# A change to a kernel

A Trainium2 kernel in raw Bass. Each change is traced through the code before it is run; then its result is given, and at the end why.

## The inputs

From the reference program:

~~~python
kernel_name = 'mk_xattn_ffn_d2_seqx_r4_d5cd06'
~~~

The reference program's inputs, by name, type and shape:

~~~text
x: float32 [2, 1024, 256]
ctx_768: float32 [2, 77, 192]
L0_xattn_Wq: float32 [256, 512]
L0_xattn_Wk: float32 [192, 512]
L0_xattn_Wv: float32 [192, 512]
L0_xattn_Wo: float32 [512, 256]
L0_xattn_bo: float32 [256]
L0_ffn_q_w: float32 [256, 256]
L0_ffn_q_b: float32 [256]
L0_ffn_k_w: float32 [256, 128]
L0_ffn_k_b: float32 [128]
L0_ffn_v_w: float32 [256, 128]
L0_ffn_v_b: float32 [128]
L0_ffn_o_w: float32 [256, 256]
L0_ffn_o_b: float32 [256]
L0_ffn_router_w: float32 [256, 8]
L0_ffn_router_b: float32 [8]
L0_ffn_w1: float32 [8, 256, 512]
L0_ffn_b1: float32 [8, 512]
L0_ffn_w2: float32 [8, 512, 256]
L0_ffn_b2: float32 [8, 256]
L1_xattn_Wq: float32 [256, 256]
L1_xattn_bq: float32 [256]
L1_xattn_Wkv: float32 [512, 192]
L1_xattn_bkv: float32 [512]
L1_xattn_Wo: float32 [256, 256]
L1_xattn_bo: float32 [256]
L1_ffn_ln1_g: float32 [256]
L1_ffn_ln1_b: float32 [256]
L1_ffn_w1: float32 [1024, 256]
L1_ffn_b1: float32 [1024]
L1_ffn_ln2_g: float32 [1024]
L1_ffn_ln2_b: float32 [1024]
L1_ffn_w2: float32 [256, 1024]
L1_ffn_b2: float32 [256]
~~~

## The kernel

This version passes the check below. Parts that the changes do not touch are left out, as marked.

~~~python
from contextlib import ExitStack
import concourse.bass as bass
import numpy as np
from concourse import mybir
F32 = mybir.dt.float32
F32R = mybir.dt.float32r
BF16 = mybir.dt.bfloat16
U32 = mybir.dt.uint32
ALU = mybir.AluOpType
ACT = mybir.ActivationFunctionType
AX = mybir.AxisListType
P = 128
BATCH, SEQ, DIM = 2, 1024, 256
TILES = BATCH * SEQ // P
PAIRS = TILES // 2
TILES_PER_BATCH = SEQ // P
KD = DIM // P
CTX, CDIM = 77, 192
# ... lines 19 to 21 left out
HJ = GH * CTX
HALF = HJ // 2
HJT = (HJ + P - 1) // P
HJR = HJ - (HJT - 1) * P
class Scope:
    def __init__(self, nc, ctx, tag):
        self.nc, self.ctx, self.tag, self.sems = nc, ctx, tag, []
        ctx.callback(self.clear)
    def sb(self, name, shape, dt=F32):
        return self.ctx.enter_context(self.nc.sbuf_tensor(f"{self.tag}_{name}", shape, dt))
    def ps(self, name, shape, dt=F32):
        return self.ctx.enter_context(self.nc.psum_tensor(f"{self.tag}_{name}", shape, dt))
    def sem(self, name):
        self.sems.append(self.nc.alloc_semaphore(f"{self.tag}_{name}"))
        return self.sems[-1]
# ... lines 37 to 39 left out
LEAD = 3
def has(t):
    return t + 1 + LEAD
def two_ago(t):
    return t - 1 + LEAD
def one_ago(t):
# ... lines 46 to 51 stand in the diff
    head = (lag + 1) // 2
    for i in range(2 * head):
# ... lines 54 to 67 left out
def phase_xattn0(nc, X, stats, prefetch, set_up, ident, x_loaded, x, ctxT, WqT, Wk, Wv, Wo, bo, mask2, identd):
    with ExitStack() as ctx:
        m = Scope(nc, ctx, "xa0")
        R = 4
# ... lines 72 to 76 left out
        wo = m.sb("wo", [P, R, DIM])
        bo_sb = m.sb("bo", [P, DIM])
        mask = m.sb("mask", [P, 2])
        kblk = m.sb("kblk", [P, BATCH, R, pair])
        vblk = m.sb("vblk", [P, BATCH, R, HJ])
        G = m.sb("G", [P, BATCH, KD, HJ])
        U = m.sb("U", [P, BATCH, HJT, DIM])
# ... lines 84 to 93 left out
        ps_x = m.ps("ps_x", [P, 512])
        ps_s = m.ps("ps_s", [P, 2, 2, 512])
        ps_p = m.ps("ps_p", [P, 2, 512])
        ps_o = m.ps("ps_o", [P, 512])
        kv_in, w_in, bo_in, zeroed = m.sem("kv_in"), m.sem("w_in"), m.sem("bo_in"), m.sem("zeroed")
        prep_pe, prep_dve, prep_act = m.sem("prep_pe"), m.sem("prep_dve"), m.sem("prep_act")
# ... lines 100 to 102 left out
        exped, summed, inverted, weighted = m.sem("exped"), m.sem("summed"), m.sem("inverted"), m.sem("weighted")
        pturned, pT_in, projected = m.sem("pturned"), m.sem("pT_in"), m.sem("projected")
        biased, added, s_next = m.sem("biased"), m.sem("added"), m.sem("s_next")
        KV_LOADS, LOADS, BO_LOADS = 7, 3, 2
# ... lines 107 to 112 stand in the diff
            for k, (at, rows) in enumerate(((0, P), (P, C2))):
                sp.dma_start(ctx_sb[0:rows, k, :], ctxT[at:at + rows, :]).then_inc(kv_in, 16)
                sp.dma_start(wk[0:rows, k, :], Wk[at:at + rows, :]).then_inc(kv_in, 16)
                sp.dma_start(wv[0:rows, k, :], Wv[at:at + rows, :]).then_inc(kv_in, 16)
# ... lines 117 to 125 left out
        def _(pe):
# ... lines 127 to 135 left out
            for b in range(BATCH):
                for k in range(KD):
                    n = b * KD + k
                    pe.wait_ge(prep_dve, 1)
                    pe.wait_ge(prep_dve, 2)
                    if n >= 2:
                        pe.wait_ge(prep_act, n - 1)
                    for r in range(R):
                        mm = pe.matmul(ps_s[:, n % 2, r // 2, (r % 2) * pair:(r % 2 + 1) * pair],
# ... lines 145 to 165 stand in the diff
                    pe.wait_ge(shifted, two_ago(t))
                    for half in range(2):
# ... lines 168 to 172 left out
                if live(i):
                    t = i
                    pe.wait_ge(normed, has(t))
                    pe.wait_ge(xT_in, one_ago(t))
# ... lines 177 to 182 stand in the diff
                    pe.wait_ge(pT_in, one_ago(t))
                    for j in range(HJT):
                        rows = U_rows(j)
                        mm = pe.transpose(ps_p[0:rows, j // 4, (j % 4) * P:(j % 4 + 1) * P],
                                          pr[:, s, j * P:j * P + rows], ident[:, :])
                    mm.then_inc(pturned, 1)
                if live(i - 4):
# ... lines 190 to 192 left out
                    for j in range(HJT):
                        rows = U_rows(j)
# ... lines 195 to 263 left out
        def _(pool):
# ... lines 265 to 268 left out
            def turn(i, par):
# ... lines 270 to 273 left out
                if live(i - 2):
# ... lines 275 to 277 left out
                    pool.tensor_tensor(v, v, rc[:, s, :].unsqueeze(2).to_broadcast([P, GH, CTX]),
                                       ALU.mult).then_inc(weighted, 1)
            turns(pool, LAG, turn)
        @block.scalar
        def _(act):
            for n in range(BATCH * KD):
# ... lines 284 to 294 stand in the diff
                act.sem_inc(s, LEAD)
            def turn(i, par):
                if live(i):
                    t = i
                    act.wait_ge(turned, has(t))
# ... lines 300 to 305 stand in the diff
                    act.wait_ge(projected, two_ago(t))
                    act.activation(pT[:, s, 0:4, :].rearrange("p k n -> p (k n)"), ps_p[:, 0, :], ACT.Copy)
                    act.activation(pT[0:HJR, s, 4, :], ps_p[0:HJR, 1, 0:P], ACT.Copy).then_inc(pT_in, 1)
# ... lines 309 to 313 left out
HEADS, HD = 16, 8
GROUP = 4
GROUPS = BATCH * HEADS // GROUP
GROWS = GROUP * HD
PARTS = 3
# ... lines 319 to 321 left out
CHUNK = 512
CHUNKS = BATCH * SEQ // CHUNK
# ... lines 324 to 334 left out
        for n, (dst, value) in enumerate(((self.q[64:MAXROW, :, :, :].bitcast(F32), 0.0),
                                          (self.k[64:MAXROW, :, :, :].bitcast(F32), 0.0),
                                          (self.k[MAXROW:MAXROW + PARTS, :, :, :].bitcast(F32), two_minus_ones),
                                          (self.v[:, :, :, :, :], 0.0), (self.v[:, :, :, :, HD:HD + 1], 1.0))):
# ... lines 339 to 342 left out
        rows = bass.ds(g * GROWS, GROWS)
# ... lines 344 to 354 left out
        self.w_in = m.sem("w_in")
        self.loads = 7
    def load(self, sp, Wq, Wk, Wv, qb, kb, vb):
        for n, src in enumerate((Wq, Wk, Wv)):
# ... lines 359 to 363 left out
def phase_qkv(nc, X, stats, W, ident, identb, B, qkd):
    with ExitStack() as ctx:
        m = Scope(nc, ctx, "qkv")
        V = B.V
        w, qb_sb, kb_sb, vb_sb, w_in = W.w, W.qb, W.kb, W.vb, W.w_in
# ... lines 369 to 372 left out
        full = m.sb("full", [P, 2, 2, CHUNK])
        part = m.sb("part", [P, 2, 2, PARTS, CHUNK], BF16)
        ps_x = m.ps("ps_x", [P, KD, CHUNK])
# ... lines 376 to 381 left out
        residual, stored = m.sem("residual"), [m.sem(f"stored{n}") for n in range(2)]
        LOADS = W.loads
        STORES = 2
        scale = float(HD) ** -0.5
# ... lines 386 to 529 left out
        ps_o = m.ps("ps_o", [P, 2, 512])
# ... lines 531 to 728 left out
EXPERTS, FF = 8, 512
FT = FF // P
CT = CHUNK // P
def f32(ap):
    return ap.bitcast(F32)
# ... lines 734 to 750 stand in the diff
    with ExitStack() as ctx:
        m = Scope(nc, ctx, "moe")
        mla_hi, mla_lo = m.sb("mla_hi", [P, KD, BATCH * SEQ], F32R), m.sb("mla_lo", [P, KD, BATCH * SEQ], F32R)
        acc = m.sb("acc", [P, TILES, DIM])
        ow_sb, ob_sb, rw_sb, rb_sb, iota_sb, b2_sb, w_in = R.ow, R.ob, R.rw, R.rb, R.iota, R.b2, R.w_in
        logit = m.sb("logit", [P, TILES, EXPERTS])
# ... lines 757 to 759 left out
        big = m.sb("big", [P, TILES])
        pair = m.sb("pair", [P, TILES, 2])
        first = m.sb("first", [P, TILES, EXPERTS])
# ... lines 763 to 766 left out
        b1_sb = m.sb("b1", [P, 2, FT])
        one = m.sb("one", [P, KD])
        g = m.sb("g", [P, 2, FT, CHUNK])
# ... lines 770 to 786 stand in the diff
        W_LEAD, HID_LEAD, OUT_LEAD, ADD_LEAD = 2 * SPLITS, 2 * FT, CHUNKS * CT + 1, CT
        EPAIRS = EXPERTS // 2
# ... lines 789 to 794 left out
        def _(sp):
            def sums(c):
                s, b, at = c % 2, c // 2, (c % 2) * CHUNK
# ... lines 798 to 818 left out
        def _(pool):
# ... lines 820 to 826 stand in the diff
                    e = i * 2 + s
                    pool.wait_ge(raw_in[s], 48 * (i + 1))
                    pool.wait_ge(out_made, OUT_LEAD + (e - 1) * CHUNKS * CT)
# ... lines 830 to 839 left out
        def _(pe):
            pe.sem_inc(out_made, OUT_LEAD)
            def project(c):
# ... lines 843 to 848 left out
                mm.then_inc(mla_made, 1)
            def route(c):
                s = c % 2
# ... lines 852 to 861 stand in the diff
            for c in range(CHUNKS):
# ... lines 863 to 868 stand in the diff
                    at = slice(c * CHUNK, (c + 1) * CHUNK)
                    for i, (w, x) in enumerate(((w1_hi, mla_hi), (w1_lo, mla_hi), (w1_hi, mla_lo))):
                        for k in range(KD):
                            mm = pe.matmul(ps_h[f][:, :], w[:, s, k, f * P:(f + 1) * P], x[:, k, at],
                                           start=i == 0 and k == 0, stop=i == 2 and k == KD - 1)
                    mm.then_inc(hid_made, 1)
            def output(n, s, sg):
                pe.wait_ge(lo_made, (n + 1) * FT)
                for t in range(CT):
                    pe.wait_ge(out_added, n * CT + t + 1)
                    for i, (x, w) in enumerate(((g_hi, w2_hi), (g_lo, w2_hi), (g_hi, w2_lo))):
                        for f in range(FT):
                            mm = pe.matmul(ps_o[t][:, 0:DIM], x[:, sg, f, t * P:(t + 1) * P], w[:, s, f, :],
# ... lines 882 to 890 stand in the diff
                    if more or j + 1 < 2 * CHUNKS:
                        if (j + 1) % CHUNKS == 0:
                            pe.wait_ge(w_ready, W_LEAD + (e0 + (j + 1) // CHUNKS + 1) * SPLITS)
                        hidden(n + 1, (j + 1) // CHUNKS % 2, (j + 1) % CHUNKS, (j + 1) % 2)
                    output(n, j // CHUNKS, j % 2)
            expert_pairs(pe, run)
        @block.scalar
# ... lines 898 to 912 stand in the diff
            act.wait_ge(routed, CHUNKS)
            with act.Fori(0, EPAIRS) as i:
                for j in range(2 * CHUNKS):
# ... lines 916 to 922 left out
        def _(dve):
# ... lines 924 to 931 left out
            dve.wait_ge(w_in, 16 * LOADS)
            divide(1)
            for c in range(CHUNKS):
# ... lines 935 to 959 stand in the diff
            linked(dve.reciprocal(big[:, :], big[:, :]))
            linked(dve.tensor_tensor(logit[:, :, :], logit[:, :, :], big[:, :].unsqueeze(2).to_broadcast(wide), ALU.mult))
            for t in range(TILES):
                dve.max(top[:, t, :], logit[:, t, :]).then_inc(chain, 1)
# ... lines 964 to 975 left out
            for n, dst in ((0, first), (1, combine)):
                dve.tensor_tensor(dst[:, :, :], iota_sb[:, :].unsqueeze(1).to_broadcast(wide),
                                  indexf[:, :, n].unsqueeze(2).to_broadcast(wide), ALU.is_equal).then_inc(placed, 1)
                dve.wait_ge(placed, n + 1)
                linked(dve.tensor_tensor(dst[:, :, :], dst[:, :, :], pair[:, :, n].unsqueeze(2).to_broadcast(wide),
# ... lines 981 to 987 stand in the diff
                    dve.tensor_tensor(g_lo[:, sg, f, :], g[:, sg, f, :], f32(g_hi[:, sg, f, :]), ALU.subtract).then_inc(lo_made, 1)
            def add(n, e, c, last):
                weight = [combine[:, c * CT + t, bass.ds(e, 1)] for t in range(CT)]
# ... lines 991 to 1019 left out
GROUPS1 = 2
# ... lines 1021 to 1023 left out
        self.wq, self.wk, self.wv, self.wo = (m.sb(n, [P, 2, DIM]) for n in ("wq", "wk", "wv", "wo"))
# ... lines 1025 to 1027 left out
        self.w_in = m.sem("w_in")
        self.loads = 14
    def load(self, sp, ctxT, Wq, Wk, Wv, Wo, bq, bk, bv, bo, mask8):
        for k, (at, rows) in enumerate(((0, P), (P, C2))):
            for dst, src in ((self.ctx, ctxT), (self.wk, Wk), (self.wv, Wv)):
                sp.dma_start(dst[0:rows, k, :], src[at:at + rows, :]).then_inc(self.w_in, 16)
        for dst, src in ((self.bq, bq), (self.bk, bk), (self.bv, bv), (self.mask, mask8)):
            sp.dma_start(dst[:, :], src).then_inc(self.w_in, 16)
        for dst, src in ((self.wq, Wq), (self.wo, Wo)):
# ... lines 1037 to 1039 left out
def phase_xattn1(nc, X, stats, W, prefetch, ident):
    with ExitStack() as ctx:
        m = Scope(nc, ctx, "xa1")
        ctx_sb, wq, wk, wv, wo, mask, w_in = W.ctx, W.wq, W.wk, W.wv, W.wo, W.mask, W.w_in
        bq_sb, bk_sb, bv_sb, bo_sb = W.bq, W.bk, W.bv, W.bo
        kblk = m.sb("kblk", [P, BATCH, GROUPS1, HJ])
        vT = m.sb("vT", [P, BATCH, GROUPS1, HJ])
        vblk = m.sb("vblk", [P, BATCH, GROUPS1, HJT, P])
# ... lines 1048 to 1056 left out
        ps_x = m.ps("ps_x", [P, 512])
        ps_s = m.ps("ps_s", [P, GROUPS1, 2, 512])
        ps_p = m.ps("ps_p", [P, 2, 512])
        ps_o = m.ps("ps_o", [P, 512])
        prep_pe, prep_dve, prep_act = m.sem("prep_pe"), m.sem("prep_dve"), m.sem("prep_act")
# ... lines 1062 to 1065 left out
        scored, maxed, shifted, exped, summed, inverted, weighted, pturned, pT_in = (
            [m.sem(f"{n}{g}") for g in range(GROUPS1)] for n in pairs)
        s_next = m.sem("s_next")
        attended, aT_in, projected, biased, added = (m.sem("attended"), m.sem("aT_in"), m.sem("projected"),
                                                     m.sem("biased"), m.sem("added"))
        LOADS = W.loads
        LAG = 5
        def rows_of(i):
            return P if i < HJT - 1 else HJR
# ... lines 1075 to 1079 left out
        def _(pe):
            pe.wait_ge(w_in, 16 * LOADS)
            for n, w in enumerate((wk, wv)):
                for g in range(GROUPS1):
                    for k, rows in enumerate((P, C2)):
# ... lines 1085 to 1103 stand in the diff
                pe.wait_ge(weighted[g], has(t))
                pe.wait_ge(pT_in[1 - g], one_ago(t) if g == 0 else has(t))
                for j in range(HJT):
                    rows = rows_of(j)
# ... lines 1108 to 1110 left out
            def turn(i, par):
# ... lines 1112 to 1138 left out
                if live(i):
                    t = i
                    pe.wait_ge(xT_in, has(t))
                    for g in range(GROUPS1):
                        for k in range(KD):
# ... lines 1144 to 1149 stand in the diff
                    pe.wait_ge(added, one_ago(t))
                    for g in range(GROUPS1):
                        for j in range(HJT):
                            rows = rows_of(j)
# ... lines 1154 to 1156 left out
            turns(pe, LAG, turn)
        @block.vector
# ... lines 1159 to 1165 stand in the diff
                        dve.scalar_tensor_tensor(
                            out=dst[:, b, g, :].rearrange("p (h j) -> p h j", h=GH),
# ... lines 1168 to 1173 stand in the diff
                if live(i):
                    t = i
                    dve.wait_ge(turned, two_ago(t))
# ... lines 1177 to 1182 stand in the diff
                        dve.wait_ge(exped[g], has(t))
                        dve.wait_ge(weighted[g], two_ago(t))
                        dve.tensor_reduce(sm[:, s, g, :], pr[:, s, g, :].rearrange("p (h j) -> p h j", j=CTX), AX.X,
                                          ALU.add).then_inc(summed[g], 1)
                        dve.wait_ge(summed[g], has(t))
                        dve.reciprocal(rc[:, s, g, :], sm[:, s, g, :]).then_inc(inverted[g], 1)
                for g in range(GROUPS1):
                    if live(i - 1):
                        t, s = i - 1, 1 - par
                        dve.wait_ge(scored[g], has(t))
                        src = ps_s[:, g, :, 0:HALF].rearrange("p a (h j) -> p a h j", j=CTX)
# ... lines 1194 to 1213 left out
        def _(pool):
# ... lines 1215 to 1217 left out
            def turn(i, par):
# ... lines 1219 to 1225 left out
                if live(i - 1):
# ... lines 1227 to 1229 left out
                    pool.tensor_tensor(X[:, x, :], X[:, x, :], bo_sb[:, :], ALU.add).then_inc(biased, 1)
            turns(pool, LAG, turn)
        @block.scalar
# ... lines 1233 to 1245 stand in the diff
                act.wait_ge(pturned[g], has(t))
                act.wait_ge(attended, two_ago(t))
                act.activation(pT[:, s, g, 0:4, :].rearrange("p k n -> p (k n)"), ps_p[:, 0, :], ACT.Copy)
                act.activation(pT[0:HJR, s, g, 4, :], ps_p[0:HJR, 1, 0:P], ACT.Copy).then_inc(pT_in[g], 1)
# ... lines 1250 to 1252 left out
            def turn(i, par):
# ... lines 1254 to 1272 left out
                if live(i):
                    t = i
                    act.wait_ge(queried, has(t))
# ... lines 1276 to 1281 stand in the diff
POOL_B1 = 512
POOL_LN = 768
ROUND = 12582912.0
# ... lines 1285 to 1288 left out
        self.b2, self.g1, self.n1 = m.sb("b2", [P, DIM]), m.sb("g1", [P, DIM]), m.sb("n1", [P, DIM])
        self.w_in, self.v_in = m.sem("w_in"), m.sem("v_in")
        self.vloads = 12
    def load(self, sp, w1T, w2T, b1, b2, g1, n1, g2, n2):
        for n, (src, k) in enumerate(((w1T, KD), (w2T, KH))):
            sp.dma_start(self.raw[:, n, :].rearrange("p (k n) -> p k n", k=k),
                         src.rearrange("(k p) n -> p k n", p=P)).then_inc(self.w_in, 16)
        for dst, src in ((self.g1, g1), (self.n1, n1), (self.b1, b1), (self.g2, g2), (self.n2, n2), (self.b2, b2)):
            for n in range(2):
                sp.dma_start(dst[64 * n:64 * (n + 1), :], src.partition_broadcast(64)).then_inc(self.v_in, 16)
def phase_ffn(nc, X, stats, W, ident, identb, out):
    with ExitStack() as ctx:
        m = Scope(nc, ctx, "ffn")
        raw, w_in, v_in = W.raw, W.w_in, W.v_in
        b1_sb, g2_sb, n2_sb, b2_sb, g1_sb, n1_sb = W.b1, W.g2, W.n2, W.b2, W.g1, W.n1
# ... lines 1304 to 1307 left out
        wsum, wmean, winv, wfac = m.sb("wsum", [P, 2]), m.sb("wmean", [P, 2]), m.sb("winv", [P, 2]), m.sb("wfac", [P, 2])
# ... lines 1309 to 1319 left out
        amax, ainv, fac = m.sb("amax", [P, TILES]), m.sb("ainv", [P, TILES]), m.sb("fac", [P, TILES])
        ps_t = m.ps("ps_t", [P, 2, 1024], BF16)
        ps_y = m.ps("ps_y", [P, 2, HID])
# ... lines 1323 to 1328 left out
        first = {n: m.sem(f"first_{n}") for n in names + ("gelued", "y_full", "y_rest")}
        second = {n: m.sem(f"second_{n}") for n in names}
        biased, stored, rest_ln = m.sem("biased"), m.sem("stored"), m.sem("rest_ln")
# ... lines 1332 to 1352 left out
                        pool.wait_ge(sems["centred"], has(t))
                        pool.tensor_tensor(zs, zs, gain[:, 0:width], ALU.mult).then_inc(sems["gained"], 1)
                        pool.wait_ge(sems["gained"], has(t))
                        pool.wait_ge(sems["rounded"], two_ago(t))
                        pool.tensor_tensor(h[:, par, 0:width], zs, shift[:, 0:width], ALU.add).then_inc(sems["quant"], 1)
# ... lines 1358 to 1377 left out
                        pe.wait_ge(sems["rounded"], has(t))
# ... lines 1379 to 1385 left out
                        pe.wait_ge(sems["used"], two_ago(t))
# ... lines 1387 to 1391 left out
                        mm.then_inc(sems["made"], 1)
# ... lines 1393 to 1397 left out
        def _(dve):
# ... lines 1399 to 1416 left out
            for sems in (first, second):
                dve.sem_inc(sems["scaled"], LEAD)
# ... lines 1419 to 1460 stand in the diff
                dve.bn_aggr(mv2[:, t, :], stats2[:, t, :]).then_inc(s_stats2, 1)
            dve.wait_ge(s_stats2, 3 * TILES)
            dve.tensor_scalar(root2[:, :], mv2[:, :, 1], EPS, None, ALU.add).then_inc(s_var2, 1)
            dve.wait_ge(s_root2, 1)
            dve.reciprocal(rstd2[:, :], root2[:, :]).then_inc(s_rstd2, 1)
# ... lines 1466 to 1480 stand in the diff
            act.wait_ge(w_in, 32)
# ... lines 1482 to 1485 left out
            for sems in (first, second):
                for n in ("centred", "rounded", "qT_in"):
                    act.sem_inc(sems[n], LEAD)
            for n in ("used", "gelued"):
# ... lines 1490 to 1505 stand in the diff
                        act.wait_ge(sems["made"], two_ago(t))
                        act.activation(qT[:, s, 0:width], ps_t[:, s, 0:width], ACT.Copy).then_inc(sems["qT_in"], 1)
                    if gelu and live(i - 4):
                        t, s = i - 4, par
                        act.wait_ge(sems["made"], has(t))
                        act.wait_ge(sems["gelued"], two_ago(t))
                        act.activation(y[:, s, :], ps_y[:, s, :], ACT.Identity, scale=fac[:, bass.ds(t, 1)]).then_inc(sems["used"], 1)
# ... lines 1513 to 1515 left out
                        act.wait_ge(sems["y_rest"], has(t))
                        act.activation(G[:, t, :], y[:, s, :], ACT.Gelu).then_inc(sems["gelued"], 1)
# ... lines 1518 to 1524 left out
def program(nc, a, out):
    with ExitStack() as ctx:
        X = ctx.enter_context(nc.sbuf_tensor("X", [P, TILES, DIM], F32))
        stats = ctx.enter_context(nc.sbuf_tensor("stats", [P, TILES, 6], F32))
        ident = ctx.enter_context(nc.sbuf_tensor("ident", [P, P], F32))
# ... lines 1530 to 1534 left out
        with ExitStack() as last:
            R, C = RouterWeights(Scope(nc, last, "rw")), CrossWeights(Scope(nc, last, "xaw"))
            with ExitStack() as attn:
                W, B = QkvWeights(Scope(nc, attn, "qkvw")), AttentionBuffers(Scope(nc, attn, "attn"))
# ... lines 1539 to 1554 left out
def layout(inputs):
# ... lines 1556 to 1561 left out
    a = {
# ... lines 1563 to 1566 left out
        "ident": np.eye(P, dtype=np.float32),
        "Wq": by_dimension(g["L0_ffn_q_w"].reshape(DIM, HEADS, 2 * HD)[:, :, :HD]),
        "qb": by_dimension(g["L0_ffn_q_b"].reshape(1, HEADS, 2 * HD)[:, :, :HD]).T,
# ... lines 1570 to 1576 stand in the diff
        "Wk1": kv1[:, 0].reshape(DIM, CDIM).T, "Wv1": kv1[:, 1].reshape(DIM, CDIM).T,
        "bq1": g["L1_xattn_bq"].reshape(GROUPS1, P).T, "bo1": g["L1_xattn_bo"],
        "bk1": bkv1[:, 0].reshape(GROUPS1, P).T, "bv1": bkv1[:, 1].reshape(GROUPS1, P).T,
# ... lines 1580 to 1596 left out
~~~

## The check

Each version is built for the chip and then run in the instruction-level simulator with its race detector on. The run must end, and the outputs must be finite and agree with the reference within bounds. A version can fail by a data race, a semaphore race, a deadlock, NaN or inf, wrong values, a read of memory that it has not written, or a refusal by the build. The simulator fills memory that was never written with NaN and refuses most reads of bytes that still belong to an earlier tile. The race detector takes semaphore waits and drains, with what follows from them, as order. Queue order serves between TensorE's matmuls and transposes, except in the row-tile case below; on another engine it does not order a compute instruction's write after an earlier compute instruction's read, whatever the distance. It also counts as data races, when nothing orders them, two engines on one PSUM bank and 32-partition quadrant, reads included; two matmuls from different row tiles of one tiling mode into one bank and quadrant; and two Pool instructions in which different Q7 cores both read or both write the same 16 partitions, the cores being counted from each operand's start partition. A wait on an engine's compute instruction covers its earlier compute instructions. Most reads of SBUF or PSUM bytes last written under another tensor's name are refused, padding included.

## Change 1, to the kernel above

~~~diff
--- before.py
+++ after.py
@@ -46,6 +46,8 @@
     return t + LEAD
 def live(t):
     return not isinstance(t, int) or 0 <= t < TILES
+def is_turn(i, n):
+    return isinstance(i, int) and i == n
 def tile_of(t, parity):
     return parity * TILES_PER_BATCH + t // 2
 def turns(eng, lag, turn):
@@ -107,6 +109,10 @@
         LAG = 4
         def U_rows(i):
             return P if i < HJT - 1 else HJR
+        def U_bank(n):
+            return ps_o if n % 2 else ps_p[:, 0, :]
+        def U_of_turn(i):
+            return range(*((2 * HJT * k + 2) // 3 for k in (i, i + 1))) if isinstance(i, int) and i < 3 else ()
         block = ctx.enter_context(nc.Block())
         @block.sync
         def _(sp):
@@ -145,21 +151,23 @@
                                        wqT[:, r, k * P:(k + 1) * P], kblk[:, b, r, :],
                                        start=True, stop=True)
                     mm.then_inc(prep_pe, 1)
-            for b in range(BATCH):
-                for i in range(HJT):
-                    n = b * HJT + i
+            def make_U(which):
+                for n in which:
+                    b, i = n // HJT, n % HJT
                     if n >= 2:
                         pe.wait_ge(prep_act, 3 + n)
                     rows = U_rows(i)
                     over = [r for r in range(R) if r * pair < i * P + rows and (r + 1) * pair > i * P]
                     for r in over:
-                        mm = pe.matmul((ps_o, ps_x)[n % 2][0:rows, 0:DIM], vblk[:, b, r, i * P:i * P + rows], wo[:, r, :],
+                        mm = pe.matmul(U_bank(n)[0:rows, 0:DIM], vblk[:, b, r, i * P:i * P + rows], wo[:, r, :],
                                        start=r == over[0], stop=r == over[-1])
                     mm.then_inc(prep_pe, 1)
             for s in (turned, scored, pturned, projected):
                 pe.sem_inc(s, LEAD)
-            pe.wait_ge(prep_act, 4 + 2 * HJT)
+            pe.wait_ge(prep_act, 4)
             def turn(i, par):
+                if is_turn(i, 3):
+                    pe.wait_ge(prep_act, 4 + 2 * HJT)
                 if live(i - 1):
                     t, s = i - 1, 1 - par
                     pe.wait_ge(xT_in, has(t))
@@ -177,6 +185,7 @@
                     for k in range(KD):
                         mm = pe.transpose(ps_x[:, k * P:(k + 1) * P], xn[:, par, k * P:(k + 1) * P], ident[:, :])
                     mm.then_inc(turned, 1)
+                make_U(U_of_turn(i))
                 if live(i - 3):
                     t, s = i - 3, 1 - par
                     pe.wait_ge(weighted, has(t))
@@ -284,11 +293,6 @@
                 act.wait_ge(prep_pe, 3 + n)
                 act.activation(G[:, n // KD, n % KD, :].rearrange("p (a c) -> p a c", a=2),
                                ps_s[:, n % 2, :, 0:HALF], ACT.Copy).then_inc(prep_act, 1)
-            for n in range(BATCH * HJT):
-                act.wait_ge(prep_pe, 3 + BATCH * KD + n)
-                rows = U_rows(n % HJT)
-                act.activation(U[0:rows, n // HJT, n % HJT, :], (ps_o, ps_x)[n % 2][0:rows, 0:DIM],
-                               ACT.Copy).then_inc(prep_act, 1)
             act.wait_ge(s_var, 1)
             act.activation(root[:, :], root[:, :], ACT.Sqrt).then_inc(s_root, 1)
             for s in (xT_in, exped, pT_in):
@@ -300,6 +304,11 @@
                     act.wait_ge(scored, two_ago(t))
                     act.activation(xT[:, par, :, :].rearrange("p k n -> p (k n)"), ps_x[:, 0:DIM],
                                    ACT.Copy).then_inc(xT_in, 1)
+                for n in U_of_turn(i):
+                    act.wait_ge(prep_pe, 3 + BATCH * KD + n)
+                    rows = U_rows(n % HJT)
+                    act.activation(U[0:rows, n // HJT, n % HJT, :], U_bank(n)[0:rows, 0:DIM],
+                                   ACT.Copy).then_inc(prep_act, 1)
                 if live(i - 3):
                     t, s = i - 3, 1 - par
                     act.wait_ge(pturned, has(t))
@@ -734,17 +743,15 @@
 class RouterWeights:
     def __init__(self, m):
         self.ow, self.ob = m.sb("ow", [P, DIM]), m.sb("ob", [P, KD])
-        self.rw, self.rb = m.sb("rw", [P, KD, EXPERTS]), m.sb("rb", [P, EXPERTS])
+        self.rw, self.rb = m.sb("rw", [P, KD, EXPERTS]), m.sb("rb", [EXPERTS, 1])
         self.iota = m.sb("iota", [P, EXPERTS])
         self.b2 = m.sb("b2", [P, EXPERTS * DIM])
         self.w_in = m.sem("w_in")
-        self.loads = 10
+        self.loads = 7
     def load(self, sp, ow, ob, rw, rb, b2, iota):
-        for dst, src in ((self.ow, ow), (self.ob, ob), (self.iota, iota)):
+        for dst, src in ((self.ow, ow), (self.ob, ob), (self.rb, rb), (self.iota, iota)):
             sp.dma_start(dst[:, :], src).then_inc(self.w_in, 16)
         sp.dma_start(self.rw[:, :, :], rw.rearrange("(k p) e -> p k e", p=P)).then_inc(self.w_in, 16)
-        for n in range(4):
-            sp.dma_start(self.rb[32 * n:32 * (n + 1), :], rb.partition_broadcast(32)).then_inc(self.w_in, 16)
         for n in range(2):
             sp.dma_start(self.b2[64 * n:64 * (n + 1), :], b2.partition_broadcast(64)).then_inc(self.w_in, 16)
 def phase_moe(nc, X, stats, R, prefetch, ident, aon, aod, w1, b1, w2):
@@ -770,17 +777,19 @@
         g_hi, g_lo = m.sb("g_hi", [P, 2, FT, CHUNK], F32R), m.sb("g_lo", [P, 2, FT, CHUNK], F32R)
         full = g[:, 0, :, :].rearrange("p (s k) n -> p s k n", k=KD)
         num, den = g[:, 1, 0:2, :], g[:, 1, 2:4, :]
+        logitT = acc[0:EXPERTS, 0:TILES // 2, :].rearrange("p t n -> p (t n)").rearrange("p (c n) -> p c n", c=CHUNKS)
         ps_h = [m.ps(f"ps_h{n}", [P, CHUNK]) for n in range(FT)]
         ps_o = [m.ps(f"ps_o{n}", [P, 512]) for n in range(CT)]
         sums_in = [m.sem(f"sums_in{n}") for n in range(2)]
-        inverted, divided, mla_made, mla_full, hi_made, mla_split = (
-            m.sem("inverted"), m.sem("divided"), m.sem("mla_made"), m.sem("mla_full"), m.sem("hi_made"), m.sem("mla_split"))
+        inverted, divided, mla_made, mla_full, mla_split = (
+            m.sem("inverted"), m.sem("divided"), m.sem("mla_made"), m.sem("mla_full"), m.sem("mla_split"))
         routed, logits, chain, placed, exped = (m.sem("routed"), m.sem("logits"), m.sem("chain"), m.sem("placed"),
                                                 m.sem("exped"))
         raw_in = [m.sem(f"raw_in{n}") for n in range(2)]
         w_ready, hid_made, hid_out, lo_made, out_made, out_added = (m.sem("w_ready"), m.sem("hid_made"), m.sem("hid_out"),
                                                                     m.sem("lo_made"), m.sem("out_made"), m.sem("out_added"))
-        b2_added, scaled, counted, set_up = m.sem("b2_added"), m.sem("scaled"), m.sem("counted"), m.sem("set_up")
+        b2_added, scaled, counted = m.sem("b2_added"), m.sem("scaled"), m.sem("counted")
+        set_up, cleared = m.sem("set_up"), m.sem("cleared")
         LOADS = R.loads
         CHAIN = 13 + 2 * TILES
         SPLITS = 5
@@ -820,7 +829,7 @@
             pool.sem_inc(w_ready, W_LEAD)
             pool.memset(one[:, :], 1.0).then_inc(set_up, 1)
             pool.wait_ge(set_up, 1)
-            pool.memset(acc[:, :, :], 0.0).then_inc(set_up, 1)
+            pool.memset(acc[:, TILES // 2:, :], 0.0).then_inc(set_up, 1)
             pool.wait_ge(set_up, 2)
             with pool.Fori(0, EPAIRS) as i:
                 for s in range(2):
@@ -852,10 +861,8 @@
                 pe.wait_ge(mla_full, c + 1)
                 if c >= 2:
                     pe.wait_ge(logits, c - 1)
-                for t in range(CT):
-                    for k in range(KD):
-                        mm = pe.matmul(ps_o[s][:, t * EXPERTS:(t + 1) * EXPERTS], full[:, s, k, t * P:(t + 1) * P],
-                                       rw_sb[:, k, :], start=k == 0, stop=k == KD - 1)
+                for k in range(KD):
+                    mm = pe.matmul(ps_o[s][0:EXPERTS, :], rw_sb[:, k, :], full[:, s, k, :], start=k == 0, stop=k == KD - 1)
                 mm.then_inc(routed, 1)
             pe.wait_ge(w_in, 16 * LOADS)
             project(0)
@@ -863,6 +870,11 @@
                 if c + 1 < CHUNKS:
                     project(c + 1)
                 route(c)
+            pe.wait_ge(logits, CHUNKS)
+            for t in range(TILES):
+                mm = pe.transpose(ps_o[2][:, t * EXPERTS:(t + 1) * EXPERTS], logitT[:, t // CT, t % CT * P:(t % CT + 1) * P],
+                                  ident[0:EXPERTS, 0:EXPERTS])
+            mm.then_inc(routed, 1)
             def hidden(n, s, c, sg):
                 for f in range(FT):
                     pe.wait_ge(hid_out, n * 2 * FT + 2 * (f + 1))
@@ -882,9 +894,11 @@
                                            start=i == 0 and f == 0, stop=i == 2 and f == FT - 1)
                     mm.then_inc(out_made, 1)
             pe.wait_ge(w_ready, W_LEAD + SPLITS)
+            pe.wait_ge(mla_full, CHUNKS)
+            pe.wait_ge(mla_split, 1)
+            hidden(0, 0, 0, 0)
             pe.wait_ge(mla_split, CHUNKS)
-            hidden(0, 0, 0, 0)
-            pe.wait_ge(logits, CHUNKS)
+            pe.wait_ge(chain, 2)
             def run(e0, more):
                 for j in range(2 * CHUNKS):
                     n = e0 * CHUNKS + j
@@ -898,15 +912,22 @@
         def _(act):
             act.sem_inc(hid_out, HID_LEAD)
             act.wait_ge(w_in, 16 * LOADS)
-            for c in range(CHUNKS):
+            def mla_out(c):
                 s = c % 2
                 act.wait_ge(mla_made, c + 1)
                 if c >= 2:
                     act.wait_ge(mla_split, c - 1)
                     act.wait_ge(routed, c - 1)
                 for k in range(KD):
-                    ins = act.activation(full[:, s, k, :], ps_h[s * KD + k][:, :], ACT.Identity, bias=ob_sb[:, k:k + 1])
+                    for dst in (full[:, s, k, :], mla_hi[:, k, c * CHUNK:(c + 1) * CHUNK]):
+                        ins = act.activation(dst, ps_h[s * KD + k][:, :], ACT.Identity, bias=ob_sb[:, k:k + 1])
                 ins.then_inc(mla_full, 1)
+            mla_out(0)
+            for c in range(CHUNKS):
+                if c + 1 < CHUNKS:
+                    mla_out(c + 1)
+                act.wait_ge(routed, c + 1)
+                act.activation(logitT[:, c, :], ps_o[c % 2][0:EXPERTS, :], ACT.Identity, bias=rb_sb[:, :]).then_inc(logits, 1)
             act.wait_ge(chain, 2)
             act.activation(logit[:, :, :], logit[:, :, :], ACT.Exp).then_inc(exped, 1)
             act.wait_ge(mla_split, CHUNKS)
@@ -935,25 +956,20 @@
                 s = c % 2
                 at = c * CHUNK
                 dve.wait_ge(mla_full, c + 1)
-                dve.tensor_copy(mla_hi[:, :, at:at + CHUNK], full[:, s, :, :]).then_inc(hi_made, 1)
-                dve.wait_ge(hi_made, c + 1)
                 dve.tensor_tensor(mla_lo[:, :, at:at + CHUNK], full[:, s, :, :], f32(mla_hi[:, :, at:at + CHUNK]),
                                   ALU.subtract).then_inc(mla_split, 1)
                 if c + 2 < CHUNKS:
                     divide(c + 2)
-                dve.wait_ge(routed, c + 1)
-                dve.tensor_tensor(logit[:, c * CT:(c + 1) * CT, :],
-                                  ps_o[s][:, 0:CT * EXPERTS].rearrange("p (t e) -> p t e", e=EXPERTS),
-                                  rb_sb[:, :].unsqueeze(1).to_broadcast([P, CT, EXPERTS]), ALU.add).then_inc(logits, 1)
             made = [0]
             def linked(ins):
                 made[0] += 1
                 ins.then_inc(chain, 1)
                 dve.wait_ge(chain, made[0])
             wide = [P, TILES, EXPERTS]
-            dve.wait_ge(logits, CHUNKS)
-            linked(dve.tensor_reduce(big[:, :], logit[:, :, :], AX.X, ALU.max))
-            linked(dve.tensor_tensor(logit[:, :, :], logit[:, :, :], big[:, :].unsqueeze(2).to_broadcast(wide),
+            dve.wait_ge(routed, CHUNKS + 1)
+            made_logits = ps_o[2][:, 0:TILES * EXPERTS].rearrange("p (t e) -> p t e", e=EXPERTS)
+            linked(dve.tensor_reduce(big[:, :], made_logits, AX.X, ALU.max))
+            linked(dve.tensor_tensor(logit[:, :, :], made_logits, big[:, :].unsqueeze(2).to_broadcast(wide),
                                      ALU.subtract))
             dve.wait_ge(exped, 1)
             linked(dve.tensor_reduce(big[:, :], logit[:, :, :], AX.X, ALU.add))
@@ -981,7 +997,9 @@
                                          ALU.mult))
             linked(dve.tensor_tensor(combine[:, :, :], combine[:, :, :], first[:, :, :], ALU.add))
             assert made[0] == CHAIN, made[0]
+            dve.memset(acc[:, 0:TILES // 2, :], 0.0).then_inc(cleared, 1)
             dve.wait_ge(set_up, 2)
+            dve.wait_ge(cleared, 1)
             def low(n, sg):
                 for f in range(FT):
                     dve.wait_ge(hid_out, HID_LEAD + n * 2 * FT + 2 * (f + 1))
@@ -1085,19 +1103,19 @@
                         mm = pe.matmul(ps_s[:, n, g, 0:BATCH * CTX], w[0:rows, k, g * P:(g + 1) * P],
                                        ctx_sb[0:rows, k, :], start=k == 0, stop=k == 1)
                     mm.then_inc(prep_pe, 1)
-            pe.wait_ge(prep_dve, 2 * BATCH * GROUPS1)
-            n = 0
-            for b in range(BATCH):
-                for g in range(GROUPS1):
-                    if n:
-                        pe.wait_ge(prep_act, n)
-                    for i in range(HJT):
-                        rows = rows_of(i)
-                        mm = pe.transpose(ps_p[0:rows, i // 4, (i % 4) * P:(i % 4 + 1) * P],
-                                          vT[:, b, g, i * P:i * P + rows], ident[:, :])
-                    mm.then_inc(prep_pe, 1)
-                    n += 1
-            pe.wait_ge(prep_act, n)
+            def v_blocks():
+                pe.wait_ge(prep_dve, 2 * BATCH * GROUPS1)
+                n = 0
+                for b in range(BATCH):
+                    for g in range(GROUPS1):
+                        if n:
+                            pe.wait_ge(prep_act, n)
+                        for i in range(HJT):
+                            rows = rows_of(i)
+                            mm = pe.transpose(ps_p[0:rows, i // 4, (i % 4) * P:(i % 4 + 1) * P],
+                                              vT[:, b, g, i * P:i * P + rows], ident[:, :])
+                        mm.then_inc(prep_pe, 1)
+                        n += 1
             for s in (turned, queried, *scored, *pturned, attended, projected):
                 pe.sem_inc(s, LEAD)
             def turn_p(t, s, g):
@@ -1144,6 +1162,10 @@
                             mm = pe.matmul(ps_x[:, g * P:(g + 1) * P], wq[:, k, g * P:(g + 1) * P], xT[:, par, k, :],
                                            start=k == 0, stop=k == KD - 1)
                     mm.then_inc(queried, 1)
+                if is_turn(i, 0):
+                    v_blocks()
+                if is_turn(i, 3):
+                    pe.wait_ge(prep_act, BATCH * GROUPS1)
                 if live(i - 4):
                     t, s = i - 4, par
                     pe.wait_ge(pT_in[1], has(t))
@@ -1159,7 +1181,7 @@
         def _(dve):
             norm_stats(dve, s_root, stats, mv, root, rstd, s_stats, s_var, s_rstd, 0)
             dve.wait_ge(w_in, 16 * LOADS)
-            for n, (dst, bias) in enumerate(((kblk, bk_sb), (vT, bv_sb))):
+            def blocks(n, dst, bias):
                 dve.wait_ge(prep_pe, 2 * (n + 1))
                 for b in range(BATCH):
                     for g in range(GROUPS1):
@@ -1168,6 +1190,7 @@
                             in0=ps_s[:, n, g, b * CTX:(b + 1) * CTX].unsqueeze(1).to_broadcast([P, GH, CTX]),
                             scalar=bias[:, g:g + 1], in1=mask[:, :].unsqueeze(2).to_broadcast([P, GH, CTX]),
                             op0=ALU.add, op1=ALU.mult).then_inc(prep_dve, 1)
+            blocks(0, kblk, bk_sb)
             for s in (normed, *maxed, *shifted, *summed, *inverted, added):
                 dve.sem_inc(s, LEAD)
             def turn(i, par):
@@ -1177,6 +1200,8 @@
                     x = tile_of(t, par)
                     dve.tensor_scalar(xn[:, par, :], X[:, x, :], mv[:, x, 0:1], rstd[:, bass.ds(x, 1)],
                                       ALU.subtract, ALU.mult).then_inc(normed, 1)
+                if is_turn(i, 0):
+                    blocks(1, vT, bv_sb)
                 if live(i - 2):
                     t, s = i - 2, par
                     for g in range(GROUPS1):
@@ -1233,13 +1258,14 @@
         def _(act):
             act.wait_ge(s_var, 1)
             act.activation(root[:, :], root[:, :], ACT.Sqrt).then_inc(s_root, 1)
-            n = 0
-            for b in range(BATCH):
-                for g in range(GROUPS1):
-                    act.wait_ge(prep_pe, 5 + n)
-                    act.activation(vblk[:, b, g, 0:4, :].rearrange("p k n -> p (k n)"), ps_p[:, 0, :], ACT.Copy)
-                    act.activation(vblk[0:HJR, b, g, 4, :], ps_p[0:HJR, 1, 0:P], ACT.Copy).then_inc(prep_act, 1)
-                    n += 1
+            def v_blocks():
+                n = 0
+                for b in range(BATCH):
+                    for g in range(GROUPS1):
+                        act.wait_ge(prep_pe, 5 + n)
+                        act.activation(vblk[:, b, g, 0:4, :].rearrange("p k n -> p (k n)"), ps_p[:, 0, :], ACT.Copy)
+                        act.activation(vblk[0:HJR, b, g, 4, :], ps_p[0:HJR, 1, 0:P], ACT.Copy).then_inc(prep_act, 1)
+                        n += 1
             for s in (xT_in, qT_in, *exped, *pT_in, aT_in):
                 act.sem_inc(s, LEAD)
             def copy_p(t, s, g):
@@ -1276,6 +1302,8 @@
                     act.wait_ge(scored[1], two_ago(t))
                     act.activation(qT[:, par, 0, :], ps_x[:, 0:P], ACT.Identity, bias=bq_sb[:, 0:1])
                     act.activation(qT[:, par, 1, :], ps_x[:, P:2 * P], ACT.Identity, bias=bq_sb[:, 1:2]).then_inc(qT_in, 1)
+                if is_turn(i, 0):
+                    v_blocks()
             turns(act, LAG, turn)
 HID = 1024
 KH = HID // P
@@ -1419,42 +1447,46 @@
             for s in (second["used"], first["y_rest"], rest_ln):
                 dve.sem_inc(s, LEAD)
             dve.wait_ge(v_in, 16 * VLOADS)
-            def quantise(sems, t, s, width, wn):
-                col = bass.ds(t, 1)
+            def quantise(sems, t, s, width, wn, others):
+                go = live(t)
+                col = bass.ds(t, 1) if go else None
                 hs = h[:, s, 0:width]
-                if width > POOL_LN:
-                    zs = z[:, s, POOL_LN:width]
-                    dve.wait_ge(sems["centred"], has(t))
-                    dve.tensor_tensor(zs, zs, g2_sb[:, POOL_LN:width], ALU.mult).then_inc(rest_ln, 1)
-                    dve.wait_ge(rest_ln, LEAD + 2 * t + 1)
-                    dve.wait_ge(sems["rounded"], two_ago(t))
-                    dve.tensor_tensor(h[:, s, POOL_LN:width], zs, n2_sb[:, POOL_LN:width], ALU.add).then_inc(rest_ln, 1)
-                    dve.wait_ge(rest_ln, LEAD + 2 * t + 2)
-                dve.wait_ge(sems["quant"], has(t))
-                dve.tensor_reduce(amax[:, col], hs, AX.X, ALU.max, apply_absolute_value=True).then_inc(sems["scaled"], 1)
-                dve.wait_ge(sems["scaled"], LEAD + 6 * t + 1)
-                dve.tensor_scalar(amax[:, col], amax[:, col], 1e-5, None, ALU.max).then_inc(sems["scaled"], 1)
-                dve.wait_ge(sems["scaled"], LEAD + 6 * t + 2)
-                dve.reciprocal(ainv[:, col], amax[:, col]).then_inc(sems["scaled"], 1)
-                dve.tensor_scalar(fac[:, col], amax[:, col], wfac[:, wn:wn + 1], None, ALU.mult).then_inc(sems["scaled"], 1)
-                dve.wait_ge(sems["scaled"], LEAD + 6 * t + 4)
-                dve.tensor_scalar(hs, hs, ainv[:, col], 127.0, ALU.mult, ALU.mult).then_inc(sems["scaled"], 1)
-                dve.wait_ge(sems["scaled"], LEAD + 6 * t + 5)
-                dve.tensor_scalar(hs, hs, 127.0, ROUND, ALU.min, ALU.add).then_inc(sems["scaled"], 1)
+                if go:
+                    dve.wait_ge(sems["quant"], has(t))
+                    dve.tensor_reduce(amax[:, col], hs, AX.X, ALU.max, apply_absolute_value=True).then_inc(sems["scaled"], 1)
+                others[0]()
+                if go:
+                    dve.wait_ge(sems["scaled"], LEAD + 6 * t + 1)
+                    dve.tensor_scalar(amax[:, col], amax[:, col], 1e-5, None, ALU.max).then_inc(sems["scaled"], 1)
+                others[1]()
+                if go:
+                    dve.wait_ge(sems["scaled"], LEAD + 6 * t + 2)
+                    dve.reciprocal(ainv[:, col], amax[:, col]).then_inc(sems["scaled"], 1)
+                    dve.tensor_scalar(fac[:, col], amax[:, col], wfac[:, wn:wn + 1], None, ALU.mult).then_inc(sems["scaled"], 1)
+                others[2]()
+                if go:
+                    dve.wait_ge(sems["scaled"], LEAD + 6 * t + 4)
+                    dve.tensor_scalar(hs, hs, ainv[:, col], 127.0, ALU.mult, ALU.mult).then_inc(sems["scaled"], 1)
+                others[3]()
+                if go:
+                    dve.wait_ge(sems["scaled"], LEAD + 6 * t + 5)
+                    dve.tensor_scalar(hs, hs, 127.0, ROUND, ALU.min, ALU.add).then_inc(sems["scaled"], 1)
             def turn1(i, par):
-                if live(i - 1):
-                    t = i - 1
-                    quantise(first, t, 1 - par, DIM, 0)
-                    dve.tensor_tensor(X[:, t, :], X[:, t, :], b2_sb[:, :], ALU.add).then_inc(biased, 1)
-                if live(i - 6):
-                    t = i - 6
-                    dve.wait_ge(first["gelued"], has(t))
-                    for n in range(2):
+                def residual():
+                    if live(i - 1):
+                        t = i - 1
+                        dve.tensor_tensor(X[:, t, :], X[:, t, :], b2_sb[:, :], ALU.add).then_inc(biased, 1)
+                def statistics(n):
+                    if live(i - 6):
+                        t = i - 6
+                        dve.wait_ge(first["gelued"], has(t))
                         dve.bn_stats(stats2[:, t, 6 * n:6 * n + 6], G[:, t, n * 512:(n + 1) * 512]).then_inc(s_stats2, 1)
-                if live(i - 4):
-                    t, ys = i - 4, y[:, par, POOL_B1:HID]
-                    dve.wait_ge(first["used"], has(t))
-                    dve.tensor_tensor(ys, ys, b1_sb[:, POOL_B1:HID], ALU.add).then_inc(first["y_rest"], 1)
+                def bias():
+                    if live(i - 4):
+                        t, ys = i - 4, y[:, par, POOL_B1:HID]
+                        dve.wait_ge(first["used"], has(t))
+                        dve.tensor_tensor(ys, ys, b1_sb[:, POOL_B1:HID], ALU.add).then_inc(first["y_rest"], 1)
+                quantise(first, i - 1, 1 - par, DIM, 0, (residual, lambda: statistics(0), lambda: statistics(1), bias))
             turns(dve, 6, turn1)
             dve.wait_ge(s_stats2, 2 * TILES)
             for t in range(TILES):
@@ -1466,15 +1498,27 @@
             dve.wait_ge(s_rstd2, 1)
             less_mean(nmr2, mv2, rstd2)
             round_weight(1)
+            dve.wait_ge(biased, TILES)
             def turn2(i, par):
+                zs = z[:, par, POOL_LN:HID]
+                def gain():
+                    if live(i):
+                        dve.wait_ge(second["centred"], has(i))
+                        dve.tensor_tensor(zs, zs, g2_sb[:, POOL_LN:HID], ALU.mult).then_inc(rest_ln, 1)
+                def shift():
+                    if live(i):
+                        dve.wait_ge(rest_ln, LEAD + 2 * i + 1)
+                        dve.wait_ge(second["rounded"], two_ago(i))
+                        dve.tensor_tensor(h[:, par, POOL_LN:HID], zs, n2_sb[:, POOL_LN:HID], ALU.add).then_inc(rest_ln, 1)
+                def result():
+                    if live(i - 5):
+                        t, s = i - 5, 1 - par
+                        dve.wait_ge(second["made"], has(t))
+                        dve.scalar_tensor_tensor(out=X[:, t, :], in0=ps_y[:, s, 0:DIM], scalar=fac[:, bass.ds(t, 1)],
+                                                 in1=X[:, t, :], op0=ALU.mult, op1=ALU.add).then_inc(second["used"], 1)
                 if live(i - 1):
-                    quantise(second, i - 1, 1 - par, HID, 1)
-                if live(i - 5):
-                    t, s = i - 5, 1 - par
-                    dve.wait_ge(second["made"], has(t))
-                    dve.wait_ge(biased, TILES)
-                    dve.scalar_tensor_tensor(out=X[:, t, :], in0=ps_y[:, s, 0:DIM], scalar=fac[:, bass.ds(t, 1)],
-                                             in1=X[:, t, :], op0=ALU.mult, op1=ALU.add).then_inc(second["used"], 1)
+                    dve.wait_ge(rest_ln, LEAD + 2 * (i - 1) + 2)
+                quantise(second, i - 1, 1 - par, HID, 1, (gain, result, shift, lambda: None))
             turns(dve, 5, turn2)
         @block.scalar
         def _(act):
@@ -1490,16 +1534,18 @@
                 act.sem_inc(first[n], LEAD)
             def layer(sems, width, x, rst, neg, gelu):
                 def turn(i, par):
+                    if live(i):
+                        t, s = i, par
+                        act.wait_ge(sems["quant"], two_ago(t))
+                        if width > POOL_LN:
+                            act.wait_ge(rest_ln, LEAD + 2 * (t - 2) + 2)
+                        act.activation(z[:, s, 0:width], x[:, t, :], ACT.Identity, bias=neg[:, bass.ds(t, 1)],
+                                       scale=rst[:, bass.ds(t, 1)]).then_inc(sems["centred"], 1)
                     if live(i - 2):
                         t, s = i - 2, par
                         act.wait_ge(sems["scaled"], LEAD + 6 * t + 6)
                         act.wait_ge(sems["turned"], two_ago(t))
                         act.activation(q[:, s, 0:width], h[:, s, 0:width], ACT.Copy, bias=-ROUND).then_inc(sems["rounded"], 1)
-                    if live(i):
-                        t, s = i, par
-                        act.wait_ge(sems["quant"], two_ago(t))
-                        act.activation(z[:, s, 0:width], x[:, t, :], ACT.Identity, bias=neg[:, bass.ds(t, 1)],
-                                       scale=rst[:, bass.ds(t, 1)]).then_inc(sems["centred"], 1)
                     if live(i - 3):
                         t, s = i - 3, 1 - par
                         act.wait_ge(sems["turned"], has(t))
@@ -1570,7 +1616,7 @@
         "Wk": by_dimension(g["L0_ffn_k_w"]), "kb": by_dimension(g["L0_ffn_k_b"]).T,
         "Wv": g["L0_ffn_v_w"], "vb": g["L0_ffn_v_b"],
         "ow": g["L0_ffn_o_w"][:P], "ob": g["L0_ffn_o_b"].reshape(KD, P).T,
-        "rw": g["L0_ffn_router_w"], "rb": g["L0_ffn_router_b"], "b2": g["L0_ffn_b2"].reshape(-1),
+        "rw": g["L0_ffn_router_w"], "rb": g["L0_ffn_router_b"].reshape(EXPERTS, 1), "b2": g["L0_ffn_b2"].reshape(-1),
         "iota": np.tile(np.arange(EXPERTS, dtype=np.float32), (P, 1)),
         "w1": g["L0_ffn_w1"], "w2": g["L0_ffn_w2"], "b1": g["L0_ffn_b1"].reshape(EXPERTS, FT, P).transpose(0, 2, 1),
         "Wq1": g["L1_xattn_Wq"].T, "Wo1": g["L1_xattn_Wo"].T,
~~~

### Trace

1. Hunks in diff order.
   - `is_turn`: a helper on turn numbers.
   - xattn0: `U_bank`, `U_of_turn`; PE `make_U` moves into turns 0 to 2, with banks ps_o and ps_p[:,0] instead of ps_o and ps_x. The wait on prep_act drops to 4 and is completed at turn 3. ACT's U copies move likewise.
   - Router weights: rb becomes [8,1], loads 10 to 7.
   - MoE: `logitT` in acc[0:8,0:8,:]. hi_made goes, cleared comes; Pool clears only half of acc. The route matmul is transposed, 16 transposes go into ps_o[2], and `hidden(0,...)` comes earlier. ACT writes mla_hi and the logits. DVE reads made_logits and clears the other half.
   - xattn1: v blocks move into turn 0 on PE, DVE and ACT.
   - FFN: `quantise` is interleaved with `others`; `gain`/`shift` come a turn earlier; ACT's z write moves first, with a rest_ln wait.
   - layout: rb reshaped.

2. U ranges. The pT copies fill blocks 0 to 3 and then block 4, so HJT=5. (10k+2)//3 for k=0..3 gives 0, 4, 7, 10: turn 0 makes 0..3, turn 1 makes 4..6, turn 2 makes 7..9. LAG=4 gives head 2, so `range(2 * head)` is four Python turns, and `is_turn(i, 3)` is reached with an int.

3. U counts. ACT's wait for G block n is 3+n, so two prep_pe increments precede G, and U block n completes at 2+4+n+1 = 3+BATCH*KD+n. That matches. PE reuses a bank for n after prep_act 3+n: four G copies plus U copies 0..n-2, which is 4+(n-1). For n=9 it waits for 12, so U7 is out. That is right.

4. Could PE and ACT block each other? PE turn 0 issues x transposes, then U0, U1, and waits 5 for U2. ACT turn 0 waits turned(0), already issued, then copies U0. In turn 1 PE issues turned(1) before U4, and ACT copies U4 after it. No cycle.

5. ps_p is next written by `pe.transpose(ps_p...` at live(i-3), turn 3; the wait 4+2*HJT heads that turn, and U is read from turn 4. Whether the left-out PE prep used ps_p or ps_o cannot be seen; waits prep_dve 2 and prep_act 4 stand before the turns. The printed lines show no conflict.

6. Router loads: ow, ob, rb, iota are 4, rw 1, b2 2, giving 7. ACT waits w_in before using rb, and bias [8,1] fits output [8,512].

7. logitT: 8 tiles × 256 = 2048 contiguous columns, split into 4×512. The matmul `ps_o[s][0:EXPERTS, :]` has lhsT [128,8], moving [128,512], one bank. The transpose takes [8,128] with identity [8,8] to [128,8]; its operands' start at partition 0 keeps all 16 in row tile 0, columns 0..127 of ps_o[2]. Clearing bits is harmless, as nothing accumulates there. Tile t takes chunk t//4 and block t%4, the token order.

8. MoE trips. ACT: mla_out(0); c=0: mla_out(1), routed 1, logits 1. PE: project(0), project(1), route(0), and so on; route(2) waits logits 1. ACT c=1: mla_out(2) needs mla_split 1 and routed 1, both already possible; then routed 2. At c=3 there is no further mla_out and routed 4 comes. DVE needs only mla_full and divide, so its dropped routed wait holds nothing that full's reuse needs: mla_out itself waits for split and routed of c-2.
   divide(c+2) follows mla_full c+1, which follows mla_made c+1, so num/den may be rewritten.

9. mla_hi: each ACT trip writes full and mla_hi for both k and increments once on the last; a wait on it covers the earlier ones. DVE's `f32(mla_hi...)` follows mla_full c+1. The output dtype is F32R, written directly by the producer.

10. Early `hidden(0, 0, 0, 0)`: it overwrites all four ps_h banks. Does ACT still read them? `pe.wait_ge(mla_full, CHUNKS)` closes that. Inputs of chunk 0 need mla_split 1, waited. Later chunks wait CHUNKS before `run`. Output overwrites ps_o[2], which DVE reads in the first two linked operations; `chain` 2 covers both. ps_o[0] and ps_o[1] were released by logits CHUNKS.

11. acc: Pool clears tiles 8..15 while ACT writes tiles 0..7, so bytes are disjoint. DVE's memset comes after routed CHUNKS+1, hence after the transposes read logitT and after ACT wrote it. DVE waits cleared before adding. PSUM operands: one per DVE instruction. The chain count keeps the same two linked steps, so CHAIN is unchanged. ACT's Exp reads logit after chain 2. Reads by others of acc in left-out lines cannot be seen; `add` stands in DVE's function.

12. xattn1. prep_pe gives 4 before the turns. DVE blocks(0) waits 2, blocks(1) waits 4, both satisfied without turn work. PE turn 0: transposes, queries, then prep_dve 8 and the v transposes. ACT turn 0 ends with v_blocks, waiting 5+n. No cycle: queried precedes v_blocks on PE.

13. ps_s holds K and V products until DVE has read them. Scores write ps_s; tile 0 needs qT, which ACT makes after queried. Could they go out in turn 0 before prep_dve 8? The query matmul of turn 0 is just before v_blocks on PE, so scores of tile 0 come later on PE, after that wait.

14. ps_p: v_blocks waits prep_act only up to 3, and the wait for 4 in turn 3 stands after the body's unseen first part, where turn_p may be called. If so, what orders the fourth copy? turn_p waits weighted[g], which follows summed, which follows exped(0) on ACT; that exp needs scores issued after v_blocks, so it stands in ACT's queue after turn 0, and its completion covers the copies. vblk is read at turn 4, after the explicit wait. Ordered.

15. FFN quantise: increments are reduce 1, max 2, reciprocal 3, fac 4, scale 5, min 6, each with the old waits. At turn 0 t=-1, so go is False, col is None and only `others` run. residual(t=i-1) follows the quant wait, which follows ACT's read of X through centred.

16. Could the earlier waits in DVE deadlock? In turn i, statistics wait gelued(i-6), which needs y_rest(i-6) from DVE turn i-2. bias waits used(i-4), behind rounded(i-2) on ACT, which needs scaled from turn i-1. Neither needs the unfinished quantise(i-1).
   Second layer: result needs made(i-5), older. shift needs rounded(i-2), which needs scaled 6(i-2)+6 from turn i-1. gain needs centred(i), first in ACT's turn.

17. rest_ln: gain(i) makes LEAD+2i+1, shift(i) LEAD+2i+2. Turn i waits LEAD+2i before reducing tile i-1. ACT's centred(t) waits LEAD+2(t-2)+2, after DVE read z of t-2; t=0 asks 1, t=1 asks 3, both the lead. For i=8: gain gives 20, shift 21; centred(10) asks 21. The h slot is released by rounded two_ago. Tail turns i≥16 skip gain and shift but still wait for tile 15.

18. ACT's moved z write lost the implied scaled(t-2) order; quant two_ago covers Pool and rest_ln covers DVE. In the first layer width 256 leaves only Pool reading z. fac and X in `result` keep used/made, and the biased wait is hoisted before the loop.

19. No fault is found in the printed lines. The riskiest new access is the ps_p reuse after the last v copy, closed by `pe.wait_ge(weighted[g], has(t))`; next is the early `hidden`, closed by `pe.wait_ge(mla_full, CHUNKS)`. The remaining doubt is the unseen prep use of xattn0's banks. The forecast is a pass.

Verdict before the run: it passes the check (chance of passing: 81 in 100).

### Result

The version passed the check.

## Why change 1 passed

A near version failed with a semaphore race:

~~~text
SemaphoreRace: DVE (I-9313) increments semaphore 126:moe_set_up from 2 to 3 and is not ordered after Pool (I-7327)'s wait for it >= 1, which can be met by Pool (I-7325) (incremented it to 1) and also by this update: on hardware the wait may pass after either.
~~~

From that version to this one:

~~~diff
--- before.py
+++ after.py
@@ -789,5 +789,6 @@
         w_ready, hid_made, hid_out, lo_made, out_made, out_added = (m.sem("w_ready"), m.sem("hid_made"), m.sem("hid_out"),
                                                                     m.sem("lo_made"), m.sem("out_made"), m.sem("out_added"))
-        b2_added, scaled, counted, set_up = m.sem("b2_added"), m.sem("scaled"), m.sem("counted"), m.sem("set_up")
+        b2_added, scaled, counted = m.sem("b2_added"), m.sem("scaled"), m.sem("counted")
+        set_up, cleared = m.sem("set_up"), m.sem("cleared")
         LOADS = R.loads
         CHAIN = 13 + 2 * TILES
@@ -997,6 +998,7 @@
             linked(dve.tensor_tensor(combine[:, :, :], combine[:, :, :], first[:, :, :], ALU.add))
             assert made[0] == CHAIN, made[0]
-            dve.memset(acc[:, 0:TILES // 2, :], 0.0).then_inc(set_up, 1)
-            dve.wait_ge(set_up, 3)
+            dve.memset(acc[:, 0:TILES // 2, :], 0.0).then_inc(cleared, 1)
+            dve.wait_ge(set_up, 2)
+            dve.wait_ge(cleared, 1)
             def low(n, sg):
                 for f in range(FT):
~~~

The place that the near version got wrong is the clear of `acc`, now split between Pool and DVE. Pool does `pool.memset(one[:, :], 1.0).then_inc(set_up, 1)`, waits for 1, clears tiles 8 to 15, increments again and waits for 2.

In the near version DVE's `memset(acc[:, 0:TILES // 2, :], 0.0)` also incremented `set_up`, and DVE waited for 3. DVE's wait on `set_up` came after its own increment, and nothing else ordered that increment after Pool's `pool.wait_ge(set_up, 1)` or after Pool's first increment, which that wait counted. That wait could therefore be met by Pool (I-7325) or by DVE (I-9313), the pair the message names. The rule comes from the message: a wait that can also be met by an increment ordered neither after it nor after the increments it counted is a semaphore race, even if the total comes out right.

The passing version gives DVE's clear its own semaphore, `.then_inc(cleared, 1)`. Among the printed increments `set_up` then has Pool alone as its source, and Pool's second one follows its wait for 1. DVE's two waits, `dve.wait_ge(set_up, 2)` and `dve.wait_ge(cleared, 1)`, still cover both halves before any add. In the kernel before the change Pool cleared all of `acc`, so no second engine was needed. Whether the near version would give wrong results on a chip was not run.

The trace in hindsight. The forecast was right, but its reasons reach the deciding place only in part. Step 11 found the halves disjoint and noted "DVE waits cleared before adding"; it never asked who else increments `set_up`, nor listed Pool's waits on it.

Step 17 is false in "Tail turns i≥16 skip gain and shift but still wait for tile 15": with `TILES` = 16, `if live(i - 1)` holds at turn 16 only among them; later tail turns have no `rest_ln` wait.

Steps 5 and 13 rested on left-out lines (the prep's banks, the place of the scores in the turn). The pass settles both doubts for the simulator only.

To carry over. When work counted on one semaphore is split to a second engine, list every wait on that semaphore, the first engine's own included, and check that no unordered increment can meet it; a separate semaphore per engine closed it here.
